# A change to a kernel

A Trainium2 kernel in raw Bass. Each change is traced through the code before it is run; then its result is given, and at the end why.

## The inputs

From the reference program:

~~~python
kernel_name = 'mk_prb_d4_jaxref_r4_5b6fe6'
~~~

The reference program's inputs, by name, type and shape:

~~~text
L0_attn_x: float32 [8, 512, 256]
L0_attn_Wq: float32 [256, 256]
L0_attn_bq: float32 [256]
L0_attn_Wk: float32 [256, 256]
L0_attn_bk: float32 [256]
L0_attn_Wv: float32 [256, 256]
L0_attn_bv: float32 [256]
L0_attn_Wo: float32 [256, 256]
L0_attn_bo: float32 [256]
L0_attn_J_attn: float32 [16, 16, 16]
L0_attn_lambda_attn: float32 []
L0_ffn_W1: float32 [1024, 256]
L0_ffn_b1: float32 [1024]
L0_ffn_W2: float32 [256, 1024]
L0_ffn_b2: float32 [256]
L0_ffn_scale: float32 []
L1_attn_Wq: float32 [256, 256]
L1_attn_Wk: float32 [256, 64]
L1_attn_Wv: float32 [256, 64]
L1_attn_Wo: float32 [256, 256]
L1_ffn_slot_init: float32 [64, 256]
L1_ffn_slot_scale: float32 [64, 1]
L1_ffn_w1: float32 [128, 512]
L1_ffn_b1: float32 [128]
L1_ffn_w2: float32 [64, 128]
L1_ffn_b2: float32 [64]
L1_ffn_gru_wih: float32 [768, 256]
L1_ffn_gru_whh: float32 [768, 256]
L1_ffn_gru_bih: float32 [768]
L1_ffn_gru_bhh: float32 [768]
L1_ffn_wv: float32 [256, 256]
L1_ffn_bv: float32 [256]
L1_ffn_wo: float32 [256, 256]
L1_ffn_bo: float32 [256]
L1_ffn_tau: float32 [1]
L2_attn_W_in: float32 [256, 1024]
L2_attn_conv_w: float32 [512, 1, 4]
L2_attn_W_x: float32 [512, 32]
L2_attn_W_dt: float32 [16, 512]
L2_attn_b_dt: float32 [512]
L2_attn_W_Bp: float32 [16, 512]
L2_attn_D_param: float32 [512]
L2_attn_W_out: float32 [512, 256]
L2_ffn_Wg: float32 [256, 8]
L2_ffn_W1: float32 [8, 256, 352]
L2_ffn_W2: float32 [8, 256, 352]
L2_ffn_W3: float32 [8, 352, 256]
L2_ffn_Ws1: float32 [256, 704]
L2_ffn_Ws2: float32 [256, 704]
L2_ffn_Ws3: float32 [704, 256]
L3_attn_Wq: float32 [256, 256]
L3_attn_Wk: float32 [256, 256]
L3_attn_Wv: float32 [256, 256]
L3_attn_Wo: float32 [256, 256]
L3_ffn_ln_gamma: float32 [256]
L3_ffn_ln_beta: float32 [256]
L3_ffn_fc1_q: int32 [256, 1024]
L3_ffn_fc1_scales: float32 [2, 1024]
L3_ffn_fc1_bias: float32 [1024]
L3_ffn_fc2_q: int32 [1024, 256]
L3_ffn_fc2_scales: float32 [8, 256]
L3_ffn_fc2_bias: float32 [256]
~~~

## The kernel

This version passes the check below. Parts that the changes do not touch are left out, as marked.

~~~python
from contextlib import ExitStack
import concourse.bass as bass
from concourse import mybir
F32 = mybir.dt.float32
BF16 = mybir.dt.bfloat16
F32R = mybir.dt.float32r
I32 = mybir.dt.int32
U32 = mybir.dt.uint32
ACT = mybir.ActivationFunctionType
ALU = mybir.AluOpType
AX = mybir.AxisListType.X
P = 128
BATCH, SEQ, DIM = 8, 512, 256
# ... lines 14 to 16 left out
GROUPS, GH = 4, 4
# ... lines 18 to 39 left out
    def at(self, l, it, k=0):
# ... lines 41 to 63 left out
        self.l, self.it, self.count = l, it, 0
# ... lines 65 to 97 left out
def e_uses(g, first=0, last=TT):
    return [(("E", g, kt, hp), "act") for kt in range(first, last) for hp in range(2)]
# ... lines 100 to 137 left out
def e3_uses(g, first=0, last=GH):
    return [(("E", g, h), "act") for h in range(first, last)]
# ... lines 140 to 144 left out
def build(nc, d, out):
    ctx = ExitStack()
    with ctx:
        def sb(name, shape, dt=F32, stack=ctx):
            return stack.enter_context(nc.sbuf_tensor(name, shape, dt))
        def ps(name, n=512, dt=F32):
            return ctx.enter_context(nc.psum_tensor(name, [P, n], dt))
        def sem(name):
            return ctx.enter_context(nc.semaphore(name))
# ... lines 154 to 299 left out
        def pe_project(pe, l, it, name, weight, m, width=P, rhs=None, offset=0):
# ... lines 301 to 303 left out
            for k in range(KT):
                ins = nc.tensor.matmul(sc.tile(l, name)[0:width, :], weight[:, k, m * P + offset:m * P + offset + width],
# ... lines 306 to 316 left out
        def pe_scores(pe, l, it, g, i, q, k):
            name = ("S", g, i)
            h, qt = i // TT, i % TT
# ... lines 320 to 323 left out
            nc.tensor.matmul(sc.tile(l, name)[:], q(g, h)[:, qt * P:(qt + 1) * P].bitcast(F32R), k(g, h).bitcast(F32R),
                             start=True, stop=True).then_inc(sc.full.sem, 1)
        def pe_max_rows(pe, l, it, g):
# ... lines 327 to 329 left out
            for qt in range(TT):
                ins = nc.tensor.transpose(bank_m[0:8, qt * P:(qt + 1) * P],
                                          msplit[:, g % 2, qt, :, :].rearrange("p a h -> p (a h)"), ident[:])
# ... lines 333 to 347 left out
        def pe_weigh_values(pe, l, it, g, kt, kv=lambda g, h: GH * g + h):
# ... lines 349 to 359 left out
        def pe0(pe, it):
# ... lines 361 to 413 left out
            for g in range(GROUPS):
                for kt in range(TT):
                    at = S3_AT if g == 1 else S_AT
                    half = (at[kt] + at[kt + 1]) // 2
                    def maxima(first, last):
                        if g + 2 < GROUPS:
                            for i in range(first, last):
# ... lines 421 to 446 left out
        def pe_weigh(pe, l, it, n, kv=lambda g, h: GH * g + h):
# ... lines 448 to 487 left out
        def act_exp(act, l, it, g, kt, hp, n=2 * SEQ):
# ... lines 489 to 529 left out
        def dve_split(dve, l, it, step, i, src, scale, ready, n=P):
# ... lines 531 to 537 left out
        def dve_values(dve, l, it, bias, n=NH):
# ... lines 539 to 547 left out
        def dve_max(dve, l, it, step, g, i):
            name = ("S", g, i)
            h, qt = i // TT, i % TT
            dve.wait_ge(*sc.filled(l, it, name))
            nc.vector.tensor_reduce(nmax[:, g % 2, qt, h:h + 1], sc.tile(l, name)[:], AX, ALU.max,
# ... lines 553 to 575 left out
        def dve0(dve, it, step):
# ... lines 577 to 602 left out
            for g in range(GROUPS):
                at = S3_AT if g == 1 else S_AT
                for n, (first, last) in enumerate(((0, at[2]), (at[2], at[3]), (at[3], 16))):
                    if g + 2 < GROUPS:
                        for i in range(first, last):
# ... lines 608 to 654 left out
        def sp_stack(sp, l, it, g, side, tile, size, width, heads):
            src = parts_dram[side, 0:2 * size, :].rearrange("(a e h) n -> (a e) h n", a=2, e=width)
            for first, n, at in ((0, 2, 0), (0, 1, 2)) if side == 0 else ((0, 1, 0), (0, 2, 1)):
                sp.dma_start(tile[at * width:(at + n) * width], src[first * width:(first + n) * width, heads])\
# ... lines 659 to 676 left out
        def sp_rounds(sp, l, it, stores, stack, q_rows):
            front, back = FRONT[l], BACK[l]
            if back:
                sp_load_next(sp, l, it)
                sp_max_rows(sp, l, it, 1, q_rows)
                sp_max_rows(sp, l, it, 2, q_rows)
            if front:
                for g in range(GROUPS):
                    sp.wait_ge(*stack_loaded[g].at(l, it))
                    fence(sp)
                for i, where in enumerate(stores):
                    sp_store_parts(sp, l, it, i, where)
                for i in range(2):
                    sp.wait_ge(*parts_stored[i].at(l, it, 16 * 2))
                    fence(sp)
                stack(0)
            if back:
                sp_max_rows(sp, l, it, 3, q_rows)
            if front:
                stack(1)
            if back:
                sp_gather_heads(sp, l, it, 0)
                sp_gather_heads(sp, l, it, 1)
            if front:
                stack(2)
                sp_max_rows(sp, l, it, 0, q_rows)
            if back:
                sp_gather_heads(sp, l, it, 2)
            if front:
                stack(3)
            if back:
                sp_gather_heads(sp, l, it, 3)
                sp_store_out(sp, l, it)
        def sp0(sp, it):
            l = ALL0
            for j, first in enumerate((1, 2, 9, 10)):
# ... lines 713 to 718 left out
                sp.dma_start(rows[:, j, :], xn[first:first + 7:2, 0, 0:DIM]).then_inc(rows_loaded.sem, 16)
# ... lines 720 to 723 left out
            def stack(g):
# ... lines 725 to 734 left out
            for g in range(3):
                stack(g)
# ... lines 737 to 740 left out
            stack(3)
# ... lines 742 to 875 left out
        def pe1(pe, l, it):
# ... lines 877 to 901 left out
            for g in range(GROUPS):
                for kt in range(TT):
                    def maxima(first, last):
                        if back if g < 2 else front:
                            for i in range(first, last):
# ... lines 907 to 1027 left out
        def dve1(dve, l, it, step):
# ... lines 1029 to 1105 left out
            def maxima(g, first, last):
                for i in range(first, last):
# ... lines 1108 to 1125 left out
                maxima(3, 8, 12)
                dve_normalise_heads(dve, l, it, 0)
                maxima(3, 12, 16)
            if front:
                weigh_slots()
            if back:
                update_slots()
            for g in range(2):
                for first, last in ((0, 8), (8, 12), (12, 16)):
                    if front:
                        maxima(g, first, last)
                    if back and first == 0:
                        dve_invert_sums(dve, l, it, g + 1)
                    if back and first == 8:
                        dve_normalise_heads(dve, l, it, g + 1)
            if back:
                dve_invert_sums(dve, l, it, GROUPS - 1)
                dve_normalise_heads(dve, l, it, GROUPS - 1)
                dve_add_out(dve, l, it)
            step.end()
        def pool1(pool, l, it, step):
            step.begin(l, it)
            if BACK[l]:
                ln_rsqrt(pool, l, it, step, 1)
                pool_residual(pool, l, it, step)
            step.end()
        def sp1(sp, l, it):
            def stack(g):
                if BACK[l]:
                    sp.wait_ge(*st.filled(l, it, ("E", g, TT - 1, 1)))
                heads = slice(GH * g, GH * g + GH)
                sp_stack(sp, l, it, g, 0, q_1[:, g, :, :], DIM, HD, heads)
                sp_stack(sp, l, it, g, 1, k_1[:, g:g + 1, :], 64, HD, slice(g, g + 1))
            sp_rounds(sp, l, it, [(i // 2, (i % 2) * (P if i < 2 else 32), DIM if i < 2 else 64, P if i < 2 else 32)
                                  for i in range(4)], stack, lambda g: q_1[96:98, g, :, :])
        full.close()
        l3 = ExitStack()
        raw = ExitStack()
        fc1_q = sb("fc1_q", [P, KT * 1024], I32, raw)
        fc1_s = sb("fc1_s", [P, KT * 1024], F32, raw)
        fc2_q = sb("fc2_q", [P, 8 * DIM], I32, raw)
        fc2_s = sb("fc2_s", [P, 8 * DIM], F32, raw)
        raw.close()
        q_3 = sb("q_3", [P, GROUPS, GH, SEQ], F32, l3)
        k_3 = sb("k_3", [P, GROUPS, GH, SEQ], F32, l3)
        src3 = sb("src3", [P, 4, SEQ], F32, l3)
        wq3 = sb("wq3", [P, KT, DIM], F32, l3)
        wk3 = sb("wk3", [P, KT, DIM], F32, l3)
        wv3 = sb("wv3", [P, KT, DIM], F32, l3)
        wo3 = sb("wo3", [P, KT, DIM], F32, l3)
        mask_q = sb("mask_q", [P, 3, DIM], BF16, l3)
        mask_k = sb("mask_k", [P, 2, DIM], BF16, l3)
        gamma = sb("gamma", [P, KT], F32, l3)
        beta = sb("beta", [P, KT], F32, l3)
        hn = sb("hn", [P, TT, DIM], F32, l3)
        hT = sb("hT", [P, KT, SEQ], F32, l3)
        stats3 = sb("stats3", [P, TT, 6], F32, l3)
        mv3 = sb("mv3", [P, TT, 2], F32, l3)
        veps3 = sb("veps3", [P, TT], F32, l3)
        rstd3 = sb("rstd3", [P, TT], F32, l3)
        fc1 = sb("fc1", [P, KT, 1024], F32, l3)
        fc2 = sb("fc2", [P, 8, DIM], F32, l3)
        fc1_b = sb("fc1_b", [P, 8], F32, l3)
        probs3 = sb("probs3", [P, 2, GH * BAND], F32, l3)
        hid3 = sb("hid3", [P, 8, SEQ], F32, l3)
        l3.close()
        attn.close()
        loads3 = [(wq3, d["wq3"]), (wk3, d["wk3"]), (wv3, d["wv3"]), (mask_q, d["mask_q"]), (mask_k, d["mask_k"]),
                  (gamma, d["gamma"]), (beta, d["beta"]), (fc1_q, d["fc1_q"]), (fc1_s, bc("fc1_s", KT * 1024)),
                  (fc1_b, d["fc1_b"]), (fc2_q, d["fc2_q"]), (fc2_s, bc("fc2_s", 8 * DIM)), (wo3, d["wo3"])]
        loaded3 = sem("loaded3")
        N3 = 16 * (len(loads3) + 1)
        dve_set3, pool_set3 = sem("dve_set3"), sem("pool_set3")
        moments3 = sig("moments3", [0, 0, 0, TT], "vector")
        rstd3_ready = sig("rstd3_ready", [0, 0, 0, 1], "gpsimd")
        hn_ready = sig("hn_ready", [0, 0, 0, TT], "vector")
        def sp_setup3(sp):
            sp.wait_ge(*y_stored.at(PRE3, 0))
            for dst, src in loads3:
                sp.dma_start(dst[:], src).then_inc(loaded3, 16)
# ... lines 1206 to 1216 stand in the diff
            pool.wait_ge(loaded3, N3)
            nc.gpsimd.memset(vext[:, :, :, HD:32], 1.0).then_inc(pool_set3, 1)
            nc.gpsimd.tensor_scalar(bias_bc[:, 0, :], bias_bc[:, 0, :], 0.5, None, ALU.mult).then_inc(pool_set3, 1)
        def pe3(pe, l, it):
            front, back = FRONT[l], BACK[l]
            def hidden(i):
                if i == 0:
                    pe.wait_ge(*done(st, l, it, "T2"))
                pe_project(pe, l, it, ("H", i), fc1, i, P, hT)
            def scores(g, i):
                h, j = i // 2, i % 2
                name = ("S", g, i)
                if i == 0:
                    pe.wait_ge(*stack_ready(l, it, g))
                for s in sc.vacated(l, it, name):
                    pe.wait_ge(*s)
                tile = sc.tile(l, name)
                nc.tensor.matmul(tile[:], ident_bf[:], mask_q[:, j:j + 2, :].rearrange("p a n -> p (a n)"),
                                 start=True, stop=False)
                for n in range(2):
# ... lines 1237 to 1244 stand in the diff
                if h == 0:
                    pe.wait_ge(*max_rows_loaded(l, it, g))
                for s in st.vacated(l, it, name):
                    pe.wait_ge(*s)
                tile = st.tile(l, name)
                mask = mask_k[:, :, :].rearrange("p a n -> p (a n)")
                for j in range(2):
                    n = SEQ - P * j
# ... lines 1253 to 1260 stand in the diff
                for s in pu.vacated(l, it, ("U", g)):
                    pe.wait_ge(*s)
                for qt in range(TT):
                    for kt in range(max(0, qt - 1), qt + 1):
                        for h in range(GH):
                            at = kt * DIM + (qt - kt) * P
                            ins = nc.tensor.matmul(bank_u[32 * h:32 * h + 32, qt * P:(qt + 1) * P],
                                                   vext[:, kt, GH * g + h, :], probs3[:, g % 2, h * BAND + at:h * BAND + at + P],
                                                   start=(kt == max(0, qt - 1)), stop=(kt == qt))
                ins.then_inc(pv_done.sem, 1)
            if back:
                pe_values(pe, l, it, wv3)
                for s in st.vacated(l, it, "T2"):
                    pe.wait_ge(*s)
                pe.wait_ge(*hn_ready.at(l, it, TT))
                for f in range(KT):
                    for t in range(TT):
                        ins = nc.tensor.transpose(st.tile(l, "T2")[:, f * SEQ + t * P:f * SEQ + (t + 1) * P],
                                                  hn[:, t, f * P:(f + 1) * P], ident[:])
                ins.then_inc(st.full.sem, 1)
                for i in range(4):
                    hidden(i)
            for g in range(GROUPS):
                for h in range(GH):
                    if back:
                        scores_t(g, h)
                        if h == 0 and g < GROUPS - 1:
                            pe_max_rows(pe, l, it, g + 1)
                    if back if g < 2 else front:
                        for i in range(2):
                            scores((g + 2) % GROUPS, 2 * h + i)
                    if back and h == 0 and g:
                        weigh(g - 1)
                    if back and g and h == 1:
                        pe_turn_sums(pe, l, it, g - 1)
                    if back and g and h == 2:
                        pe_spread_sums(pe, l, it, g - 1)
                    if front and h == 1 and g == 3:
                        pe_max_rows(pe, l, it, 0)
                if front and g == 0:
                    pe_transpose_xn(pe, l, it)
                    pe.wait_ge(*done(st, l, it, "T"))
                    pe_project(pe, l, it, "Q0", wq3, 0)
                    pe_project(pe, l, it, "K0", wk3, 0)
                    pe_project(pe, l, it, "Q1", wq3, 1)
                    pe_project(pe, l, it, "K1", wk3, 1)
                if back and g == 1:
                    for i in range(4, 8):
                        hidden(i)
            if back:
                for s in st.vacated(l, it, "OUT"):
                    pe.wait_ge(*s)
                pe.wait_ge(*done(sc, l, it, ("H", 7)))
                for t in range(TT):
                    for i in range(8):
                        nc.tensor.matmul(st.tile(l, "OUT")[:, t * DIM:(t + 1) * DIM], hid3[:, i, t * P:(t + 1) * P],
                                         fc2[:, i, :], start=(i == 0 and t % 2 == 0), stop=False)
                    if t == 0:
                        weigh(GROUPS - 1)
                    if t == 1:
                        pe_turn_sums(pe, l, it, GROUPS - 1)
                    if t == 2:
                        pe_spread_sums(pe, l, it, GROUPS - 1)
                pe_out_heads(pe, l, it, wo3)
        def act3(act, l, it, step):
            front, back = FRONT[l], BACK[l]
            step.begin(l, it)
            def hidden(i):
                act.wait_ge(*sc.filled(l, it, ("H", i)))
                nc.scalar.activation(hid3[:, i, :], sc.tile(l, ("H", i))[:], ACT.Silu,
                                     bias=fc1_b[:, i:i + 1]).then_inc(sc.free["act"].sem, 1)
            if back:
                act.wait_ge(*st.filled(l, it, "T2"))
                for f in range(KT):
                    ins = nc.scalar.activation(hT[:, f, :], st.tile(l, "T2")[:, f * SEQ:(f + 1) * SEQ], ACT.Identity,
                                               bias=beta[:, f:f + 1], scale=gamma[:, f:f + 1])
                ins.then_inc(st.free["act"].sem, 1)
                for i in range(4):
                    hidden(i)
            for g in range(GROUPS):
# ... lines 1341 to 1350 left out
                        if h == 0 and g:
                            act_copy_sums(act, l, it, g - 1)
                    if front and h == 1 and g == 3:
                        act_max_rows(act, l, it, 0)
                if front and g == 0:
                    act_copy_xnT(act, l, it)
                    for i, name in enumerate(("Q0", "K0", "Q1", "K1")):
                        act.wait_ge(*sc.filled(l, it, name))
                        if i == 0:
                            act.wait_ge(*split.at(l, it))
                        nc.scalar.activation(src3[:, i, :], sc.tile(l, name)[:], ACT.Copy).then_inc(sc.free["act"].sem, 1)
                if back and g == 1:
                    for i in range(4, 8):
                        hidden(i)
            if back:
                act_copy_sums(act, l, it, GROUPS - 1)
            step.end()
        def dve3(dve, l, it, step):
            front, back = FRONT[l], BACK[l]
            step.begin(l, it)
            def maxima(g, first, last):
                for i in range(first, last):
                    h, j = i // 2, i % 2
                    dve.wait_ge(*sc.filled(l, it, ("S", g, i)))
                    nc.vector.tensor_reduce(nmax[:, g % 2, 2 * j:2 * j + 2, h],
                                            sc.tile(l, ("S", g, i))[:, :].rearrange("p (a n) -> p a n", a=2), AX, ALU.max,
                                            negate=True).then_inc(sc.free["dve"].sem, 1)
                if last == 8:
                    dve_split_max(dve, l, it, step, g, ("S", g, 7))
            if back:
                dve.wait_ge(*xn_ready.at(l, it))
                for t in range(TT):
                    step.mark(nc.vector.bn_stats(stats3[:, t, :], xn[:, t, 0:DIM]))
                step.wait()
                fence(dve)
                for t in range(TT):
                    nc.vector.bn_aggr(mv3[:, t, :], stats3[:, t, :]).then_inc(moments3.sem, 1)
                dve_values(dve, l, it, None)
                dve.wait_ge(*rstd3_ready.at(l, it, 1))
                for t in range(TT):
                    nc.vector.tensor_scalar(hn[:, t, :], xn[:, t, 0:DIM], mv3[:, t, 0:1], rstd3[:, t:t + 1],
                                            ALU.subtract, ALU.mult).then_inc(hn_ready.sem, 1)
                ln_stats(dve, l, it, step, 1)
                maxima(2, 0, 4)
                dve.wait_ge(*xres_ready.at(l, it, 1))
                ln_normalise(dve, l, it, 1)
                maxima(2, 4, 8)
            if front:
                for i, name in enumerate(("Q0", "K0", "Q1", "K1")):
                    dve_split(dve, l, it, step, i, src3[:, i, :], 1.0 if i % 2 else 0.25, done(sc, l, it, name))
            for g, part in ((3, back), (0, front), (1, front)):
                for first, last in ((0, 4), (4, 6), (6, 8)):
                    if part:
                        maxima(g, first, last)
                    if back and first == 0:
                        dve_invert_sums(dve, l, it, (g + 1) % GROUPS)
                    if back and first == 4:
                        dve_normalise_heads(dve, l, it, (g + 1) % GROUPS)
            if back:
                dve_invert_sums(dve, l, it, GROUPS - 1)
                dve_normalise_heads(dve, l, it, GROUPS - 1)
                dve_add_out(dve, l, it)
            step.end()
        def pool3(pool, l, it, step):
            step.begin(l, it)
            if BACK[l]:
                pool.wait_ge(*moments3.at(l, it, TT))
                fence(pool)
                step.mark(nc.gpsimd.tensor_scalar(veps3[:], mv3[:, :, 1], EPS, None, ALU.add))
                step.wait()
                nc.gpsimd.tensor_tensor(rstd3[:], veps3[:], mhalf[:], ALU.pow).then_inc(rstd3_ready.sem, 1)
                ln_rsqrt(pool, l, it, step, 1)
                pool.wait_ge(*xres_loaded.at(l, it, 16))
                step.mark(nc.gpsimd.tensor_tensor(xres[:], xres[:], bias_bc[:, 0:1, :].to_broadcast([P, TT, DIM]), ALU.add))
                step.wait()
                nc.gpsimd.tensor_tensor(xres[:], xres[:], xn[:, :, 0:DIM], ALU.add).then_inc(xres_ready.sem, 1)
            step.end()
        def sp3(sp, l, it):
            def stack(g):
                if BACK[l]:
# ... lines 1431 to 1437 stand in the diff
        wx = sb("wx", [P, CT, 48], F32, l2)
        wx_raw = sb("wx_raw", [P, CT, 32], F32, l2)
        wdb = sb("wdb", [48, SEQ], F32, l2)
        bdt = sb("bdt", [P, CT], F32, l2)
        dpar = sb("dpar", [P, CT], F32, l2)
        wout = sb("wout", [P, CT, DIM], F32, l2)
        wg = sb("wg", [P, KT, 8], F32, l2)
        prio = sb("prio", [P, 8], F32, l2)
        moe_a = sb("moe_a", [P, NE, KT, 352], F32, l2)
        moe_b = sb("moe_b", [P, NE, KT, 352], F32, l2)
        moe_c = sb("moe_c", [P, NE, 3, DIM], F32, l2)
        xc = sb("xc", [P, CT, SEQ + 3], F32, l2)
        cv = sb("cv", [P, CT, SEQ], F32, l2)
        u = sb("u", [P, CT, SEQ], F32, l2)
        sz = sb("sz", [P, CT, SEQ], F32, l2)
        xp = sb("xp", [48, SEQ], F32, l2)
        dtb = sb("dtb", [P, CT, SEQ], F32, l2)
        ub = sb("ub", [P, CT, SEQ], F32, l2)
        sil = sb("sil", [P, 2, SEQ], F32, l2)
        hm = sb("hm", [P, 2, 3, SEQ], F32, l2)
        rl = sb("rl", [P, TT, 8], F32, l2)
        hot = sb("hot", [P, 2, TT, 8], F32, l2)
        tmp8 = sb("tmp8", [P, 2, TT, 8], F32, l2)
        vtop = sb("vtop", [P, 8, TT], F32, l2)
        wtok = sb("wtok", [P, TT, 8], F32, l2)
        l2.close()
        loads2 = [(win, d["win"]), (wg, d["wg"]), (prio, bc("prio", 8)), (conv, d["conv"]), (wx_raw, d["wx"]),
                  (bdt, d["bdt"]), (dpar, d["dpar"])]
        loaded2, loaded2b, dve_set2 = sem("loaded2"), sem("loaded2b"), sem("dve_set2")
        N2 = 16 * len(loads2)
        moe_loaded = [sem(f"moe_loaded{e}") for e in range(NE)]
        cv_ready = sig("cv_ready", [0, 0, CT, 0], "vector")
        u_ready = sig("u_ready", [0, 0, CT, 0], "scalar")
        dt_raw = sig("dt_raw", [0, 0, CT, 0], "vector")
        dt_ready = sig("dt_ready", [0, 0, CT, 0], "scalar")
        gap_ready = sig("gap_ready", [0, 0, 1, 0], "vector")
        gap_exp = sig("gap_exp", [0, 0, 1, 0], "scalar")
        hm_ready = sig("hm_ready", [0, 0, 3 * NE, 0], "vector")
        y_ready = sig("y_ready", [0, 0, 1, 0], "vector")
        def sp_setup2(sp):
            sp.wait_ge(*y_stored.at(ALL2, 0))
            for dst, src in loads2:
                sp.dma_start(dst[:], src).then_inc(loaded2, 16)
            for e in (8, 9, 0):
                for dst, name in ((moe_a, "moe_a"), (moe_b, "moe_b"), (moe_c, "moe_c")):
                    sp.dma_start(dst[:, e], d[name][:, e]).then_inc(moe_loaded[e], 16)
            sp.dma_start(wdb[0:16, :], d["wdt"]).then_inc(loaded2b, 16)
            sp.dma_start(wdb[32:48, :], d["wbp"]).then_inc(loaded2b, 16)
            sp.dma_start(wout[:], d["wout"]).then_inc(loaded2b, 16)
            for e in range(1, 8):
                for dst, name in ((moe_a, "moe_a"), (moe_b, "moe_b"), (moe_c, "moe_c")):
                    sp.dma_start(dst[:, e], d[name][:, e]).then_inc(moe_loaded[e], 16)
        def dve_setup2(dve):
            dve.wait_ge(loaded2, N2)
            nc.vector.memset(xc[:, :, 0:3], 0.0).then_inc(dve_set2, 1)
            nc.vector.memset(wx[:, :, 16:32], 0.0).then_inc(dve_set2, 1)
            nc.vector.tensor_copy(wx[:, :, 0:16], wx_raw[:, :, 0:16]).then_inc(dve_set2, 1)
            nc.vector.tensor_copy(wx[:, :, 32:48], wx_raw[:, :, 16:32]).then_inc(dve_set2, 1)
        def pe2(pe, it):
            l = ALL2
            pe_transpose_xn(pe, l, it)
            pe.wait_ge(*done(st, l, it, "T"))
            for s in sc.vacated(l, it, "R"):
                pe.wait_ge(*s)
            for t in range(TT):
                for k in range(KT):
                    ins = nc.tensor.matmul(sc.tile(l, "R")[:, t * 8:t * 8 + 8], xnT[:, k, t * P:(t + 1) * P], wg[:, k, :],
                                           start=(k == 0), stop=(k == 1))
            ins.then_inc(sc.full.sem, 1)
            for c in range(CT):
                pe_project(pe, l, it, ("XC", c), win, c)
            for c in range(CT):
                pe_project(pe, l, it, ("Z", c), win, CT + c)
            def expert_in(e):
                pe.wait_ge(moe_loaded[e], 48)
                for i, (at, n) in enumerate(HT):
                    pe_project(pe, l, it, ("A", e, i), moe_a[:, e], 0, n, None, at)
                    pe_project(pe, l, it, ("B", e, i), moe_b[:, e], 0, n, None, at)
            def expert_out(e, order):
                for s in st.vacated(l, it, ("Y", e)):
# ... lines 1518 to 1729 left out
            sp.dma_start(dst, xres[:]).then_inc(y_stored.sem, 16)
        loads0 = [(ident, d["ident"]), (wq0, d["wq0"]), (wk0, d["wk0"]), (wv0, d["wv0"]), (bq0, d["bq0"]), (bk0, d["bk0"]),
                  (vbias, bc("bv0", DIM)), (w1, d["w1"]), (j_rows, d["j0"]), (same_head, d["same_head"]),
                  (lam, bc("lam0", 1)), (lscale, bc("scale0", 1, 4)), (b10, d["b10"]), (w2, d["w2"]), (wo0, d["wo0"])]
        N0 = 16 * (len(loads0) + 2)
        @block.sync
        def _(sp):
            open_signals(sp, "sync")
            sp.dma_start(xl[:], x_tok[0]).then_inc(x_loaded.sem, 16)
            for dst, src in loads0:
                sp.dma_start(dst[:], src).then_inc(consts, 16)
            sp.dma_start(bias_bc[:, 0, :], bc("bo0", DIM)).then_inc(consts, 16)
            sp.dma_start(bias_bc[:, 1, :], bc("b20", DIM)).then_inc(consts, 16)
            with sp.Fori(0, BATCH) as it:
                sp0(sp, it)
            sp_setup1(sp)
            sp1(sp, PRE1, 0)
            with sp.Fori(0, BATCH - 1) as it:
                sp1(sp, MAIN1, it)
            sp1(sp, POST1, 0)
            sp_setup2(sp)
            with sp.Fori(0, BATCH) as it:
                sp2(sp, it)
            sp_setup3(sp)
            sp3(sp, PRE3, 0)
            with sp.Fori(0, BATCH - 1) as it:
                sp3(sp, MAIN3, it)
            sp3(sp, POST3, 0)
            sp.wait_ge(y_stored.sem, y_stored.start + 16 * BATCH * LAYERS)
        @block.gpsimd
        def _(pool):
            open_signals(pool, "gpsimd")
            step = Chain(pool, sem("pool_step"), spread([1, 1, 1, 3]), 2)
            nc.gpsimd.memset(mhalf[:], -0.5).then_inc(step.sig.sem, 1)
            pool.wait_ge(step.sig.sem, 1)
            pool.wait_ge(ln_moments.sem, TT)
            fence(pool)
            nc.gpsimd.tensor_scalar(veps[:], mv[:, :, 1], EPS, None, ALU.add).then_inc(step.sig.sem, 1)
            pool.wait_ge(step.sig.sem, 2)
            nc.gpsimd.tensor_tensor(rstd[:], veps[:], mhalf[:], ALU.pow).then_inc(ln_rstd.sem, 1)
            pool.wait_ge(consts, N0)
            nc.gpsimd.memset(xn[:, :, DIM:DIM + 1], 1.0).then_inc(pool_setup, 1)
            nc.gpsimd.memset(vext[:, :, :, HD:32], 1.0).then_inc(pool_setup, 1)
            nc.gpsimd.tensor_tensor(bias_bc[:, 0, :], bias_bc[:, 0, :], bias_bc[:, 1, :], ALU.add).then_inc(pool_setup, 1)
            pool.wait_ge(dve_setup, 6)
            pool.wait_ge(pool_setup, 3)
            with pool.Fori(0, BATCH) as it:
                pool0(pool, it, step)
            pool.wait_ge(loaded1, N1)
            pool.wait_ge(dve_pre1, 11)
            pool1(pool, PRE1, 0, step)
            with pool.Fori(0, BATCH - 1) as it:
                pool1(pool, MAIN1, it, step)
            pool1(pool, POST1, 0, step)
            pool.wait_ge(loaded2, N2)
            with pool.Fori(0, BATCH) as it:
                pool2(pool, it, step)
            pool_setup3(pool)
            pool.wait_ge(pool_set3, 2)
            pool3(pool, PRE3, 0, step)
            with pool.Fori(0, BATCH - 1) as it:
                pool3(pool, MAIN3, it, step)
            pool3(pool, POST3, 0, step)
        @block.scalar
        def _(act):
            open_signals(act, "scalar")
            step = Chain(act, sem("act_step"), spread([0, 0, 4, 0]))
            act.sem_inc(step.sig.sem, 1)
            act.dma_start(xs[0:BATCH, :, :], d["x"]).then_inc(xs_copied, 16)
            act.dma_start(xs[BATCH * LAYERS, :, :], d["x"][0]).then_inc(xs_copied, 16)
            act.wait_ge(dve_setup, 6)
            act.wait_ge(pool_setup, 3)
            with act.Fori(0, BATCH) as it:
                act0(act, it, step)
            act.wait_ge(dve_set1, 5)
            act.wait_ge(dve_pre1, 11)
            act1(act, PRE1, 0, step)
            with act.Fori(0, BATCH - 1) as it:
                act1(act, MAIN1, it, step)
            act1(act, POST1, 0, step)
# ... lines 1810 to 1816 stand in the diff
            act3(act, POST3, 0, step)
        @block.vector
        def _(dve):
            open_signals(dve, "vector")
            step = Chain(dve, sem("dve_step"), spread(STEPS_DVE), TT)
            dve.wait_ge(x_loaded.sem, 16)
            for t in range(TT):
                nc.vector.bn_stats(stats[:, t, :], xl[:, t, :]).then_inc(step.sig.sem, 1)
            dve.wait_ge(step.sig.sem, TT)
            fence(dve)
            for t in range(TT):
                nc.vector.bn_aggr(mv[:, t, :], stats[:, t, :]).then_inc(ln_moments.sem, 1)
            ln_normalise(dve, 0, 0, 0)
            dve.wait_ge(consts, N0)
            nc.vector.tensor_copy(ident_bf[:], ident[:]).then_inc(dve_setup, 1)
            nc.vector.memset(k_a[96:98, :, :, :], 1.0).then_inc(dve_setup, 1)
            nc.vector.tensor_scalar(lmask[:], ident[0:4, 0:4], lscale[:, 0:1], None, ALU.mult).then_inc(dve_setup, 1)
            nc.vector.tensor_scalar(same_head[:], same_head[:], lam[:, 0:1], None, ALU.mult).then_inc(dve_setup, 1)
            dve.wait_ge(dve_setup, 4)
            for k in range(KT):
                nc.vector.tensor_tensor(jbd[:, k, :, :], j_rows[:, k, :, None].to_broadcast([P, HD, NH]),
                                        same_head[:, None, :].to_broadcast([P, HD, NH]), ALU.mult).then_inc(dve_setup, 1)
            dve.wait_ge(pool_setup, 3)
            with dve.Fori(0, BATCH) as it:
                dve0(dve, it, step)
            dve_setup1(dve)
            dve1(dve, PRE1, 0, step)
            with dve.Fori(0, BATCH - 1) as it:
                dve1(dve, MAIN1, it, step)
            dve1(dve, POST1, 0, step)
            dve_setup2(dve)
            dve.wait_ge(dve_set2, 4)
            with dve.Fori(0, BATCH) as it:
                dve2(dve, it, step)
            dve_setup3(dve)
            dve.wait_ge(pool_set3, 2)
            dve3(dve, PRE3, 0, step)
            with dve.Fori(0, BATCH - 1) as it:
                dve3(dve, MAIN3, it, step)
            dve3(dve, POST3, 0, step)
        @block.tensor
        def _(pe):
            open_signals(pe, "tensor")
            pe.wait_ge(dve_setup, 6)
            pe.wait_ge(pool_setup, 3)
            with pe.Fori(0, BATCH) as it:
                pe0(pe, it)
            pe_setup1(pe)
            pe.wait_ge(dve_set1, 5)
            pe.wait_ge(dve_pre1, 11)
            pe1(pe, PRE1, 0)
            with pe.Fori(0, BATCH - 1) as it:
                pe1(pe, MAIN1, it)
            pe1(pe, POST1, 0)
# ... lines 1871 to 1877 stand in the diff
                pe3(pe, MAIN3, it)
            pe3(pe, POST3, 0)
def kernel(**inputs):
    import numpy as np
    from concourse import bacc
    from concourse.bass_utils import run_bass_kernel_spmd
    def arr(name):
        return np.ascontiguousarray(inputs[name])
    def by_rows(w):
        return np.ascontiguousarray(w.reshape(-1, P, w.shape[-1]).transpose(1, 0, 2))
    def columns(b):
        return np.ascontiguousarray(b.reshape(-1, P).T)
    def dim_major(w):
        return w.reshape(NH, HD, *w.shape[1:]).swapaxes(0, 1).reshape(w.shape)
    a = {
        "x": arr("L0_attn_x"),
        "ident": np.eye(P, dtype=np.float32),
        "wq0": by_rows(dim_major(arr("L0_attn_Wq")).T),
        "wk0": by_rows(dim_major(arr("L0_attn_Wk")).T),
        "wv0": by_rows(arr("L0_attn_Wv").T),
        "wo0": by_rows(arr("L0_attn_Wo").T),
        "bq0": columns(dim_major(arr("L0_attn_bq"))),
        "bk0": columns(dim_major(arr("L0_attn_bk"))),
        "bv0": arr("L0_attn_bv"),
        "bo0": arr("L0_attn_bo"),
        "j0": by_rows(arr("L0_attn_J_attn").swapaxes(0, 1).reshape(DIM, HD)),
        "same_head": np.tile(np.eye(NH, dtype=np.float32), (P // NH, 1)),
        "lam0": arr("L0_attn_lambda_attn").reshape(1),
        "w1": by_rows(arr("L0_ffn_W1").T),
        "b10": columns(arr("L0_ffn_b1")),
        "w2": by_rows(arr("L0_ffn_W2").T),
        "b20": arr("L0_ffn_b2"),
        "scale0": arr("L0_ffn_scale").reshape(1),
    }
    def even_odd(w, heads):
        return w.reshape(DIM, heads, HD // 2, 2).transpose(0, 3, 2, 1).reshape(DIM, heads * HD)
    inverse = (1.0 / 10000.0 ** (np.arange(0, DIM, 2, dtype=np.float32) / np.float32(DIM))).astype(np.float32)
    angle = np.arange(SEQ, dtype=np.float32)[:, None] * inverse[None, :]
    angle_q = angle.reshape(SEQ, NH, HD // 2).transpose(2, 1, 0).reshape(P, SEQ)
    angle_k = np.repeat(angle[:, :HD // 2].T, 4, axis=0)
    w1_1 = arr("L1_ffn_w1")
    a |= {
        "wq1": by_rows(even_odd(arr("L1_attn_Wq"), NH)),
        "wk1": by_rows(even_odd(arr("L1_attn_Wk"), 4)),
        "wv1": by_rows(arr("L1_attn_Wv")),
        "wo1": by_rows(arr("L1_attn_Wo")),
        "cos1": np.cos(angle_q), "sin1": np.sin(angle_q),
        "cosk": np.cos(angle_k), "sink": np.sin(angle_k),
        "w1x": by_rows(w1_1[:, :DIM].T), "w1s": by_rows(w1_1[:, DIM:].T),
        "b11": columns(arr("L1_ffn_b1")),
        "w21": np.ascontiguousarray(arr("L1_ffn_w2").T),
        "b21": arr("L1_ffn_b2"),
        "tau": arr("L1_ffn_tau"),
        "slots": arr("L1_ffn_slot_init"), "slot_scale": arr("L1_ffn_slot_scale"),
        "wih": by_rows(arr("L1_ffn_gru_wih").T), "whh": by_rows(arr("L1_ffn_gru_whh").T),
        "bih": columns(arr("L1_ffn_gru_bih")), "bhh": columns(arr("L1_ffn_gru_bhh")),
        "wvs": by_rows(arr("L1_ffn_wv").T), "bvs": columns(arr("L1_ffn_bv")),
        "wos": by_rows(arr("L1_ffn_wo").T), "bo1": arr("L1_ffn_bo"),
    }
    def experts(name, shared):
        w = np.concatenate([arr(name), shared], axis=0)
        return np.ascontiguousarray(w.reshape(NE, -1, P, w.shape[-1]).transpose(2, 0, 1, 3))
    def halves(name):
        return arr(name).reshape(DIM, 2, 352).transpose(1, 0, 2)
    w3 = np.concatenate([arr("L2_ffn_W3"), arr("L2_ffn_Ws3").reshape(2, 352, DIM)], axis=0)
    w3 = np.concatenate([w3, np.zeros((NE, 32, DIM), np.float32)], axis=1)
    conv_w = arr("L2_attn_conv_w").reshape(CT, P, 4).transpose(1, 0, 2)
    a |= {
        "win": by_rows(arr("L2_attn_W_in")),
        "conv": np.ascontiguousarray(conv_w),
        "wx": by_rows(arr("L2_attn_W_x")),
        "wdt": arr("L2_attn_W_dt"), "wbp": arr("L2_attn_W_Bp"),
        "bdt": columns(arr("L2_attn_b_dt")), "dpar": columns(arr("L2_attn_D_param")),
        "wout": by_rows(arr("L2_attn_W_out")),
        "wg": by_rows(arr("L2_ffn_Wg")),
        "prio": np.arange(8, 0, -1, dtype=np.float32),
        "moe_a": experts("L2_ffn_W1", halves("L2_ffn_Ws1")),
        "moe_b": experts("L2_ffn_W2", halves("L2_ffn_Ws2")),
        "moe_c": np.ascontiguousarray(w3.reshape(NE, 3, P, DIM).transpose(2, 0, 1, 3)),
    }
# ... lines 1958 to 1961 left out
    after = np.where(key > query, 0, low)
# ... lines 1963 to 1980 left out
~~~

## The check

Each version is built for the chip and then run in the instruction-level simulator with its race detector on. The run must end, and the outputs must be finite and agree with the reference within bounds. A version can fail by a data race, a semaphore race, a deadlock, NaN or inf, wrong values, a read of memory that it has not written, or a refusal by the build. The simulator fills memory that was never written with NaN and refuses most reads of bytes that still belong to an earlier tile.

## Change 1, to the kernel above

~~~diff
--- before.py
+++ after.py
@@ -1206,11 +1206,13 @@
             sp.dma_start(bias_bc[:, 0, :], bc("fc2_b", DIM)).then_inc(loaded3, 16)
         def dve_setup3(dve):
             dve.wait_ge(loaded3, N3)
-            nc.vector.memset(k_3[32:50, :, :, :], 1.0).then_inc(dve_set3, 1)
+            nc.vector.memset(k_3[0:96, :, :, :], 0.0).then_inc(dve_set3, 1)
+            nc.vector.memset(k_3[96:98, :, :, :], 1.0).then_inc(dve_set3, 1)
+            nc.vector.memset(q_3[0:96, :, :, :], 0.0).then_inc(dve_set3, 1)
             nc.vector.scalar_tensor_tensor(fc1[:, :, :].rearrange("p k n -> p (k n)"), fc1_q[:], -128.0, fc1_s[:],
                                            ALU.add, ALU.mult).then_inc(dve_set3, 1)
             nc.vector.tensor_scalar(fc2_s[:], fc2_s[:], 0.5, None, ALU.mult).then_inc(dve_set3, 1)
-            dve.wait_ge(dve_set3, 3)
+            dve.wait_ge(dve_set3, 5)
             nc.vector.scalar_tensor_tensor(fc2[:, :, :].rearrange("p k n -> p (k n)"), fc2_q[:], -128.0, fc2_s[:],
                                            ALU.add, ALU.mult).then_inc(dve_set3, 1)
         def pool_setup3(pool):
@@ -1237,8 +1239,8 @@
                     qt = 2 * j + n
                     first = max(0, qt - 1) * P
                     width = (qt + 1) * P - first
-                    ins = nc.tensor.matmul(tile[:, (n + 1) * DIM - width:(n + 1) * DIM], q_3[0:48, g, h, qt * P:(qt + 1) * P].bitcast(F32R),
-                                           k_3[0:48, g, h, first:first + width].bitcast(F32R), start=False, stop=(n == 1))
+                    ins = nc.tensor.matmul(tile[:, (n + 1) * DIM - width:(n + 1) * DIM], q_3[0:96, g, h, qt * P:(qt + 1) * P].bitcast(F32R),
+                                           k_3[0:96, g, h, first:first + width].bitcast(F32R), start=False, stop=(n == 1))
                 ins.then_inc(sc.full.sem, 1)
             def scores_t(g, h):
                 name = ("E", g, h)
@@ -1253,8 +1255,8 @@
                     nc.tensor.matmul(tile[:, j * SEQ:j * SEQ + n], ident_bf[:], mask[:, 0:n], start=True, stop=False)
                     for kt in (2 * j, 2 * j + 1):
                         w = min(2 * P, SEQ - kt * P)
-                        ins = nc.tensor.matmul(tile[:, kt * DIM:kt * DIM + w], k_3[0:50, g, h, kt * P:(kt + 1) * P].bitcast(F32R),
-                                               q_3[0:50, g, h, kt * P:kt * P + w].bitcast(F32R), start=False, stop=(kt % 2 == 1))
+                        ins = nc.tensor.matmul(tile[:, kt * DIM:kt * DIM + w], k_3[0:98, g, h, kt * P:(kt + 1) * P].bitcast(F32R),
+                                               q_3[0:98, g, h, kt * P:kt * P + w].bitcast(F32R), start=False, stop=(kt % 2 == 1))
                 ins.then_inc(st.full.sem, 1)
             def weigh(g):
                 pe.wait_ge(*done(st, l, it, ("E", g, GH - 1)))
@@ -1431,7 +1433,7 @@
                     sp.wait_ge(*st.filled(l, it, ("E", g, GH - 1)))
                 for side, tile in enumerate((q_3, k_3)):
                     sp_stack(sp, l, it, g, side, tile[:, g, :, :], DIM, HD, slice(GH * g, GH * g + GH))
-            sp_rounds(sp, l, it, [(i % 2, i // 2 * P, DIM, P) for i in range(4)], stack, lambda g: q_3[48:50, g, :, :])
+            sp_rounds(sp, l, it, [(i % 2, i // 2 * P, DIM, P) for i in range(4)], stack, lambda g: q_3[96:98, g, :, :])
         l2 = ExitStack()
         win = sb("win", [P, KT, 1024], F32, l2)
         conv = sb("conv", [P, CT, 4], F32, l2)
@@ -1810,7 +1812,7 @@
             act.wait_ge(dve_set2, 4)
             with act.Fori(0, BATCH) as it:
                 act2(act, it, step)
-            act.wait_ge(dve_set3, 4)
+            act.wait_ge(dve_set3, 6)
             act3(act, PRE3, 0, step)
             with act.Fori(0, BATCH - 1) as it:
                 act3(act, MAIN3, it, step)
@@ -1871,7 +1873,7 @@
             pe.wait_ge(dve_set2, 4)
             with pe.Fori(0, BATCH) as it:
                 pe2(pe, it)
-            pe.wait_ge(dve_set3, 4)
+            pe.wait_ge(dve_set3, 6)
             pe.wait_ge(pool_set3, 2)
             pe3(pe, PRE3, 0)
             with pe.Fori(0, BATCH - 1) as it:
~~~

### Trace

**Step 1. The hunks in order.**
- `dve_setup3`: the memset of `k_3[32:50]` to 1.0 becomes three memsets, `k_3[0:96]` to 0.0, `k_3[96:98]` to 1.0 and `q_3[0:96]` to 0.0, each adding 1 to `dve_set3`. The inner wait goes from 3 to 5.
- `scores`: operands `q_3` and `k_3` go from rows 0:48 to rows 0:96.
- `scores_t`: operands go from rows 0:50 to rows 0:98.
- `sp3`: the destination of the max rows goes from `q_3[48:50]` to `q_3[96:98]`.
- scalar block: the wait on `dve_set3` goes from 4 to 6.
- tensor block: the wait on `dve_set3` goes from 4 to 6.

**Step 2. Semaphore counts.** The increments in `dve_setup3` are now three memsets, the `fc1` product, the `fc2_s` scaling and the `fc2` product, six in all. The five before the inner wait are the memsets, `fc1` and `fc2_s`, so `dve.wait_ge(dve_set3, 5)` is met only when all five are complete. The sixth is `fc2`, and ACT and PE wait for 6. The counts agree and every increment comes from one engine.

**Step 3. Which rows hold data?** `vext[:, :, :, HD:32]` needs HD below 32. GROUPS × GH is 16 heads over DIM 256, so HD = 16. `sp_stack` for side 0 writes `tile[at * width:(at + n) * width]` with (n, at) = (2, 0) and (1, 2), which are rows 0:32 and 32:48. Side 1 has (1, 0) and (2, 1), rows 0:16 and 16:48. Rows 48:96 are therefore never written by the stacks. In `scores`, rows 48:96 are contracted on both sides. Their only printed writers are the new memsets of `q_3[0:96]` and `k_3[0:96]`, which give zero times zero. For `scores_t`, rows 96:98 are 1.0 in `k_3` and the max rows in `q_3`, through `lambda g: q_3[96:98, g, :, :]`. The algebra holds: the two max rows are still added once each, and the padding adds nothing.

**Step 4. Operand legality.** The memsets start at partitions 0 and 96. Matmul operands start at partition 0 with 96 or 98 rows, at most 128. The two operands of each product start on the same partition. Nothing here exceeds a limit, and no tile grows.

**Step 5. Does the memset of `q_3` touch anything live?** The old setup never wrote `q_3`, so this is a new access. The allocation lines decide it:
`raw = ExitStack()`, then `fc1_q = sb("fc1_q", [P, KT * 1024], I32, raw)`, `fc1_s`, `fc2_q = sb("fc2_q", [P, 8 * DIM], I32, raw)`, `fc2_s`, then `raw.close()`, then `q_3 = sb("q_3", [P, GROUPS, GH, SEQ], F32, l3)`.
The four raw tiles are freed before `q_3` is allocated, so `q_3` takes the space that they had. In bytes per partition, with KT = 256/128 = 2:
- `fc1_q` 2 × 1024 × 4 = 8192, at offset 0.
- `fc1_s` 8192, at offset 8192.
- `fc2_q` 8 × 256 × 4 = 8192, at offset 16384.
- `fc2_s` 8192, at offset 24576.
- Total 32768.

`q_3` is 4 × 4 × 512 × 4 = 32768 bytes. With a stack-like allocator it covers all four raw tiles exactly: g = 0 is `fc1_q`, g = 1 `fc1_s`, g = 2 `fc2_q`, g = 3 `fc2_s`. `k_3` begins just past them, so the `k_3` memsets are harmless. That also explains why the old code could fill `k_3` before dequantising.

**Step 6. Running `dve_setup3` by hand.** `dve.wait_ge(loaded3, N3)` passes once all the loads have landed, `fc1_q` through `fc2_s` included, so the memset is ordered after the DMA writes. Next:
1. `k_3[0:96]` becomes 0.
2. `k_3[96:98]` becomes 1.
3. `nc.vector.memset(q_3[0:96, :, :, :], 0.0)` writes all 32768 bytes on partitions 0 to 95.
4. `scalar_tensor_tensor(fc1..., fc1_q[:], -128.0, fc1_s[:], ...)` reads the first 16384 of those bytes.

Between 3 and 4 there is no wait. Both run on VectorE, so is queue order enough? The Trainium skill's Vector engine page states that the pipeline drain does not make a same-engine read-after-write safe, and that a semaphore is needed; stale reads were measured. The kernel agrees: `dve.wait_ge(dve_set3, 5)` stands between the `fc2_s` scaling and its reader, both on VectorE. So the write of `q_3` and the read of `fc1_q` and `fc1_s` are unordered accesses to the same bytes. The next line, `tensor_scalar(fc2_s[:], fc2_s[:], 0.5, ...)`, reads and writes bytes 24576 to 32767 and is equally unordered against the memset.

**Step 7. What would the values be if the order held?** On partitions 0 to 95, `fc1` would be (0 − 128) × 0 = 0. `fc2_s` would be 0 as well, and `fc2`, read after the wait for 5, would be 0 there. Partitions 96 to 127 would keep the true weights. Most of layer 3's feed-forward contribution would vanish. The bytes have been written, so there is no NaN from unwritten memory.

**Step 8. The remaining places.** The later stacks and max-row loads into `q_3` come through `sp3`. Their sources descend from `Q0`/`K0` projections that PE issues after `pe.wait_ge(dve_set3, 6)`, so the memsets finish first. `sp_max_rows` itself is left out, but it receives only a moved row range of the same size. The ACT wait of 6 covers all of the setup. No cycle appears: no VectorE wait gained a new source.

**Step 9. Weighing.** The padding, rows and counts hold. The fault is the zeroing of `q_3` over the live raw weights. It is met first in `dve_setup3`, where the memset and the `fc1` product touch the same bytes with no wait on any schedule, so the race detector should stop there. The forecast is a data race.

Verdict before the run: it fails with a data race (chance of passing: 4 in 100).

### Result

The version failed with a data race.

~~~text
RaceCondition: Single-core race (core 0)
READ(fc1_q) without proper synchronization with prior op WRITE(q_3) which is DVE instruction #3257, but this READ is only synchronized with DVE instructions through #3254.
Prior Instruction I-4652 : DVE Memset out=[dt.float32@q_3_set:[[8192, 96], [1, 8192]]] mode=Const constant=0  update:S[dve_set3]++1
Current Instruction I-4653 : DVE TensorScalarPtr out=[dt.float32@fc1_set:[[2048, 128], [1, 2048]]] in=[dt.int32@fc1_q_set:[[2048, 128], [1, 2048]], -128, dt.float32@fc1_s_set:[[2048, 128], [1, 2048]]] op0=AluOpType.add reverse0=False op1=AluOpType.mult reverse1=False apply_transpose=False is_tensor_scalar_addr=False is_scalar_tensor_tensor=True is_tensor_tensor_scan=False negate_second_output=False  update:S[dve_set3]++1
~~~

## Trying a fix

Step 6 found this: the WRITE of `q_3` (#3257, I-4652) and the READ of `fc1_q` (I-4653) share bytes, and the read is synchronized only through #3254. The zeroing must follow the `fc2` product, the last reader of the raw tiles; waiting earlier would only order the corruption.

~~~diff
--- before.py
+++ after.py
@@ -1209,11 +1209,12 @@
             nc.vector.memset(k_3[0:96, :, :, :], 0.0).then_inc(dve_set3, 1)
             nc.vector.memset(k_3[96:98, :, :, :], 1.0).then_inc(dve_set3, 1)
-            nc.vector.memset(q_3[0:96, :, :, :], 0.0).then_inc(dve_set3, 1)
             nc.vector.scalar_tensor_tensor(fc1[:, :, :].rearrange("p k n -> p (k n)"), fc1_q[:], -128.0, fc1_s[:],
                                            ALU.add, ALU.mult).then_inc(dve_set3, 1)
             nc.vector.tensor_scalar(fc2_s[:], fc2_s[:], 0.5, None, ALU.mult).then_inc(dve_set3, 1)
-            dve.wait_ge(dve_set3, 5)
+            dve.wait_ge(dve_set3, 4)
             nc.vector.scalar_tensor_tensor(fc2[:, :, :].rearrange("p k n -> p (k n)"), fc2_q[:], -128.0, fc2_s[:],
                                            ALU.add, ALU.mult).then_inc(dve_set3, 1)
+            dve.wait_ge(dve_set3, 5)
+            nc.vector.memset(q_3[0:96, :, :, :], 0.0).then_inc(dve_set3, 1)
         def pool_setup3(pool):
             pool.wait_ge(loaded3, N3)
~~~

The wait for 4 covers two `k_3` memsets, `fc1` and `fc2_s`; the wait for 5 adds the `fc2` product, so every raw read precedes the memset. The sixth increment is the memset, which ACT and PE await. The stacks fill rows 0:48 only after PE's projections, so zeroing cannot erase them. Remaining risks are a fault in left-out helpers and values from the wider contractions; both look small. Chance of passing: 90 in 100.

The patched version passed the check.

The run confirms that the moved memset and both counts pass, with values within bounds; the patched version was not run on a chip. It cures the fault: the raw tiles are read before `q_3` is zeroed, and the widened rows stay. That the stacks come later rests partly on left-out helpers.

## Why change 1 failed

The deciding rule is that memory reused after `raw.close()` is free only once its last reader has finished, and the change put the memset of `q_3` before the readers of the raw tiles. The message reports the read of `fc1_q` that follows this write with no wait between them: program order on VectorE does not make a read after a write safe, and the Trainium skill's Vector engine page asks for a semaphore.

Before the change the setup wrote `k_3`, past the raw tiles, and left `q_3` alone until the later stacks and max rows.

A chip would be harmed too (not run): the memset is issued first and overwrites weights still needed.

The trace in hindsight. The forecast was right. Step 5 decided it by adding up the raw tiles against `q_3`, and step 6 named the very pair that the message reports; both hold.

The result settles step 5's condition "With a stack-like allocator" for `fc1_q`. The overlap with the other three raw tiles rests on that same addition.

Step 7's zeroed weights were not run, but follow from the order of the lines if that order and the overlap of step 5 hold. The patched version lacks that fault, since its memset follows the `fc2` product. Step 8's remark on `sp_max_rows` rests partly on left-out lines; the patched version keeps the same row range and passes.

To carry over. When a write is added to a tile allocated after another stack was closed, add up which freed tiles its bytes cover, and check that it comes after the last use of what each of them then holds, with a wait wherever program order alone does not order the two.
